# A change to a kernel

A Trainium2 kernel in raw Bass for eight cores. Each change is traced through the code before it is run; then its result is given, and at the end why.

## The inputs

From the reference program:

~~~python
kernel_name = 'mk_metaformer_d2_conv_nchw128_8f74b1'
~~~

The reference program's inputs, by name, type and shape, before any split over the cores:

~~~text
x: float32 [16, 128, 28, 28]
L0_conv_W: float32 [128, 128, 3, 3]
L0_ffn_sigma: float32 [16]
L0_ffn_phi: float32 [4096, 16]
L0_ffn_M_u: float32 [4, 3, 128, 128]
L0_ffn_M_phi_plus: float32 [4, 16, 128, 128]
L0_ffn_M_phi_minus: float32 [4, 16, 128, 128]
L0_ffn_log_weights: float32 [4]
L0_ffn_gumbel: float32 [4]
L1_conv_weights: float32 [128, 128, 3, 3]
L1_conv_bias: float32 [128]
L1_ffn_gate_w: float32 [64, 128]
L1_ffn_gate_b: float32 [64]
L1_ffn_weight1: float32 [64, 129, 512]
L1_ffn_weight2: float32 [64, 513, 128]
~~~

## The kernel

This version passes the check below. Parts that the changes do not touch are left out, as marked.

~~~python
from contextlib import ExitStack
import concourse.bass as bass
from concourse import mybir
F32 = mybir.dt.float32
BF16 = mybir.dt.bfloat16
ALU = mybir.AluOpType
ACT = mybir.ActivationFunctionType
AX_X = mybir.AxisListType.X
CORES = 8
IMAGES = 16
B, C, H, W = IMAGES // CORES, 128, 28, 28
T = H * W
HALF = T // 2
ROWS = H // 2
# ... lines 15 to 18 left out
RG = 32
HOLD_START, HOLD_NORM, HOLD_MAX, HOLD_TURN = 9, 4, 17, 5
STRIPS = 4
STRIP = HALF // STRIPS
GROUPS = 4
PER_GROUP = C // GROUPS
SLOT_SETS = 4
N_OPT, K_F, N_LAG = 4, 16, 3
FRACS = (1, 2, 4, 8)
NF = T // 2
PT, PN = 98, T // 2 // 98
SLOTS = 128 // K_F
MAT_PART = (0, 1, 2, 0, 1, 2, 0, 1)
HAT_PART = (0, 0, 0, 1, 1, 1, 2, 2)
# ... lines 33 to 37 left out
QUAD = 4
CHUNK_QUADS = (13, 12, 12, 12, 13, 12, 12, 12)
# ... lines 40 to 44 left out
YR = 2 * B * 2 * QUAD
E, HID, O = 64, 512, 128
HC = HID // 128
TT, NT = 112, T // 112
EG = E // GROUPS
TE = 4
TSTEPS = EG // TE
# ... lines 52 to 65 left out
class Tile:
    def __init__(self, j, tap, merged):
# ... lines 68 to 70 left out
        self.cols = slice(int(self.dx == 0), W - int(self.dx == 2))
# ... lines 72 to 82 left out
PIECE_STEPS = STEPS // PIECES
# ... lines 84 to 107 left out
def act_runs():
    on = {(t.j, t.tap, g) for tiles in DISTANCE_STEPS[:PIECE_STEPS] for g, t in enumerate(tiles) if t.on_act}
    runs = []
    for j, tap, g in sorted(on):
        if (j, tap, g - 1) not in on:
# ... lines 113 to 115 left out
            runs.append((j, tap, slice(g, stop)))
    return runs
class Mem:
    def __init__(self, nc, ctx, tag):
        self.nc, self.ctx, self.tag = nc, ctx, tag
    def sb(self, name, shape, dt=F32, side="left"):
        return self.ctx.enter_context(self.nc.sbuf_tensor(f"{self.tag}_{name}", shape, dt, side=side))
# ... lines 123 to 128 left out
    def sems(self, names):
        return [self.sem(s) for s in names.split()]
def cols(h):
    return slice(h * HALF, (h + 1) * HALF)
def strip(i):
    return slice(i * STRIP, (i + 1) * STRIP)
def grid(ap):
    return ap.rearrange("p (h w) -> p h w", w=W)
def frame_inner(xpad):
    def inner(q):
        b, h = divmod(q, 2)
        return xpad[:, b, 1 + ROWS * h:1 + ROWS * (h + 1), 1:W + 1]
    return inner
def quarter(x, first=0):
    def at(q):
        b, h = divmod(q, 2)
        return x[:, b, first + h * HALF:first + (h + 1) * HALF]
    return at
def hold_clock(pe, const, bank, n):
    for _ in range(n):
        pe.matmul(bank[:, 0:C], const["mean"][:], const["mean"][:], start=True, stop=True)
class Norm:
    def __init__(self, nc, ctx, tag, const, eps, stat, source, inner, room=None):
        m = Mem(nc, ctx, tag)
        self.const, self.eps, self.stat, self.source, self.inner = const, eps, stat, source, inner
# ... lines 154 to 158 left out
        self.mean_ok, self.centred, self.squared, self.var_ok, self.sd_ok, self.rs_ok, self.spread, self.normed = m.sems(
            "mean_ok centred squared var_ok sd_ok rs_ok spread normed")
    def pe_means(self, pe, image_in=None):
        for q in range(QUARTERS):
            if image_in and q % 2 == 0:
                pe.wait_ge(*image_in[q // 2])
            pe.matmul(self.stat[q][:, 0:HALF], self.const["mean"][:], self.source(q), start=True, stop=True).then_inc(self.mean_ok, 1)
    def pe_variances(self, pe):
        for q in range(QUARTERS):
            pe.wait_ge(self.squared, q + 1)
            for i in range(STRIPS):
                mm = pe.matmul(self.stat[0][RG * q:RG * (q + 1), 0:STRIP], self.const["gather"][:, RG - 1 - i:2 * RG - 1 - i],
                               self.sq[:, q, strip(i)], start=(i == 0), stop=(i == STRIPS - 1))
        mm.then_inc(self.var_ok, 1)
        hold_clock(pe, self.const, self.stat[QUARTERS - 1], HOLD_NORM)
    def pe_spreads(self, pe):
        pe.wait_ge(self.rs_ok, 1)
        for i in range(STRIPS):
            for q in range(QUARTERS):
                rows = slice(RG * q, RG * (q + 1))
                mm = pe.matmul(self.stat[q][:, strip(i)], self.const["spread"][rows, i], self.sd[rows], start=True, stop=True)
                if i == STRIPS - 1:
                    mm.then_inc(self.spread, 1)
# ... lines 182 to 185 left out
    def act_roots(self, act):
        act.wait_ge(self.var_ok, 1)
        act.activation(self.sd, self.stat[0][:, 0:STRIP], ACT.Sqrt, bias=self.const["eps"][:, self.eps:self.eps + 1])\
           .then_inc(self.sd_ok, 1)
    def dve_centre(self, dve):
        for q in range(QUARTERS):
            dve.wait_ge(self.mean_ok, q + 1)
            dve.tensor_tensor(self.inner(q), grid(self.source(q)), grid(self.stat[q][:, 0:HALF]), ALU.subtract).then_inc(self.centred, 1)
    def dve_scale(self, dve):
        for q in range(QUARTERS):
            dve.wait_ge(self.spread, q + 1)
            dve.tensor_tensor(self.inner(q), self.inner(q), grid(self.stat[q][:, 0:HALF]), ALU.mult).then_inc(self.normed, 1)
# ... lines 198 to 200 left out
def layer0_distance(nc, dram, const, gates, x, fp, parts_stored):
    wts, hard, sig = gates["wts"], gates["hard"], gates["sig"]
    with ExitStack() as ctx:
        m = Mem(nc, ctx, "a")
        z = m.sb("z", [128, B, 1 + T + 1])
# ... lines 206 to 209 left out
        signed_sum = m.sb("signed_sum", [128, C])
        edge_sum = m.sb("edge_sum", [RG, C])
        edges = m.sb("edges", [RG, T])
        sides = m.sb("sides", [RG, 4])
        selectors = m.sb("selectors", [128, PER_GROUP * PER_GROUP])
        signed_all = m.sb("signed_all", [128, 1])
        ones = m.sb("ones", [128, C])
        row3 = m.sb("row3", [128, B, T])
        box = m.sb("box", [128, B, T])
        diff = m.sb("diff", [128, SLOT_SETS, GROUPS, B, T])
# ... lines 220 to 225 left out
        phi = m.sb("phi", [PT, 2, PN, RG])
        dft = m.sb("dft", [PT, 2, T])
        norm = Norm(nc, ctx, "an", const, 0, fp, quarter(x), lambda q: grid(quarter(z, 1)(q)))
        strips = dft[:], norm.sq[0:PT].rearrange("p (a h) t -> p a (h t)", a=2)
        acc = m.banks("acc", QUARTERS)
        w_in, ident_in, small_in, cand_in, const_ok, cleared, spread_ok = m.sems(
            "w_in ident_in small_in cand_in const_ok cleared spread_ok")
        x_in = m.sems("x_in0 x_in1")
        step, gate_neg, exp_ok, sig_ok, framed, ones_ok, neg_ok, tables_ok = m.sems(
            "step gate_neg exp_ok sig_ok framed ones_ok neg_ok tables_ok")
        sum_copied, summed, phi_in, signs_ok, constants_ok, constants_taken, act_tile, dve_tile, set_free = m.sems(
            "sum_copied summed phi_in signs_ok constants_ok constants_taken act_tile dve_tile set_free")
        SIGNED, SIGN_SUMS = 1, 2 + GROUPS
        combined, cut = m.sems("combined cut")
        strip_in = m.sems("strip_in0 strip_in1")
        strip_used, edges_ok = m.sems("strip_used edges_ok")
        EDGES_DONE = 9
        block = ctx.enter_context(nc.Block())
        FILTERS = {FILTER_STEP + FILTER_EVERY * i: i for i in range(PN)}
        def image(t):
            return z[:, :, 1:1 + T].rearrange("p b (h w) -> p b h w", w=W)[
# ... lines 247 to 252 left out
        def _(sp):
# ... lines 254 to 257 left out
            sp.dma_start(const["ident"][:], dram["ident"]).then_inc(ident_in, 16)
            sp.dma_start(w[:], dram["w0"]).then_inc(w_in, 16)
            def load_strip(i):
# ... lines 261 to 264 left out
                sp.dma_start(strips[i % 2], dram["dft"][:, :, i]).then_inc(strip_in[i % 2], 16)
            sp.dma_start(phi[:], dram["phi"]).then_inc(phi_in, 16)
            for piece in range(PIECES):
                part = slice(piece * PIECE, (piece + 1) * PIECE)
# ... lines 269 to 271 left out
                if piece == 0:
                    for i in range(PN):
# ... lines 274 to 279 left out
        def _(pool):
            pool.memset(z[:, :, 0:1], 0.0).then_inc(framed, 1)
            pool.memset(z[:, :, T + 1:T + 2], 0.0).then_inc(framed, 1)
# ... lines 283 to 292 left out
        def _(act):
# ... lines 294 to 302 left out
            for n, tiles in enumerate(DISTANCE_STEPS):
                piece, at = divmod(n, PIECE_STEPS)
                if at in CUT_AT:
                    part = CUT_AT[at]
# ... lines 307 to 309 left out
                    act.activation(mpart[:, part], ab[:], ACT.Copy).then_inc(cut, 1)
                if n == SUMS_STEP - 1:
                    act.activation(row3[:], z[:, :, 1:1 + T], ACT.Copy).then_inc(sum_copied, 1)
                if n == SUMS_STEP + 2:
                    act.wait_ge(summed, 2)
                    act.activation(box[:], row3[:], ACT.Copy).then_inc(sum_copied, 1)
# ... lines 316 to 325 left out
        def _(dve):
# ... lines 327 to 331 left out
            dve.memset(const["mean"][:], 1.0 / C).then_inc(const_ok, 1)
            dve.memset(const["eps"][:, 0:1], EPS_C)
            dve.memset(const["eps"][:, 1:2], EPS_T)
            dve.memset(const["gather"][:], 0.0).then_inc(cleared, 1)
            dve.wait_ge(cleared, 1)
            dve.memset(const["gather"][:, RG - 1:RG], 1.0 / C).then_inc(const_ok, 1)
            dve.wait_ge(small_in, 48)
            then(dve.tensor_tensor(soft[:], logw[:], gum[:], ALU.add))
            then(dve.tensor_reduce(col[:, 0:1], soft[:], AX_X, ALU.max))
            dve.tensor_scalar(col[:, 1:2], col[:, 0:1], -1.0, None, ALU.mult).then_inc(gate_neg, 1)
            norm.dve_centre(dve)
            dve.wait_ge(ident_in, 16)
            for q in range(QUARTERS):
                rows = slice(RG * q, RG * (q + 1))
                dve.tensor_copy(const["spread"][rows], const["ident"][rows, RG * q:RG * q + STRIPS, None].to_broadcast([RG, STRIPS, C]))\
                   .then_inc(spread_ok, 1)
            dve.wait_ge(w_in, 16)
            dve.tensor_scalar(neg[:], w[:], -1.0, None, ALU.mult).then_inc(neg_ok, 1)
            norm.dve_invert(dve)
            dve.wait_ge(exp_ok, 1)
            then(dve.tensor_reduce(col[:, 2:3], soft[:], AX_X, ALU.add))
            then(dve.reciprocal(col[:, 3:4], col[:, 2:3]))
            then(dve.tensor_scalar(soft[:], soft[:], col[:, 3:4], None, ALU.mult))
            norm.dve_scale(dve)
            def gate_step(i):
# ... lines 357 to 360 left out
                elif i <= N_OPT:
                    then(dve.tensor_tensor(hard[:, i - 1:i], same[:, i - 1:i], col[:, 5:6], ALU.mult))
                    then(dve.tensor_tensor(col[:, 5:6], col[:, 5:6], hard[:, i - 1:i], ALU.subtract))
                else:
                    then(dve.tensor_tensor(wts[:], hard[:], soft[:], ALU.subtract))
                    then(dve.tensor_tensor(wts[:], wts[:], soft[:], ALU.add))
            def sum_step(i):
                if i < 2:
                    dve.wait_ge(sum_copied, 1)
                    dst = row3[:].rearrange("p b (h w) -> p b h w", w=W)
                    src = z[:, :, 1:1 + T].rearrange("p b (h w) -> p b h w", w=W)
                    to, of = (slice(1, W), slice(0, W - 1)) if i == 0 else (slice(0, W - 1), slice(1, W))
                    to, of = dst[:, :, :, to], src[:, :, :, of]
                else:
                    dve.wait_ge(sum_copied, 2)
                    to, of = (slice(W, T), slice(0, T - W)) if i == 2 else (slice(0, T - W), slice(W, T))
                    to, of = box[:, :, to], row3[:, :, of]
                if i % 2:
                    dve.wait_ge(summed, i)
                dve.tensor_tensor(to, to, of, ALU.add).then_inc(summed, 1)
            def edges_step(i):
                table = edges[:].rearrange("r (h w) -> r h w", w=W)
                taps = const["ident"][0:RG, 0:TAPS].rearrange("r (y x) -> r y x", x=3)
                if i == 0:
                    dve.memset(edges[:], 0.0).then_inc(edges_ok, 1)
                    for k, its in enumerate((taps[:, 0, :], taps[:, 2, :], taps[:, :, 0], taps[:, :, 2])):
                        dve.tensor_reduce(sides[:, k:k + 1], its, AX_X, ALU.add).then_inc(edges_ok, 1)
# ... lines 388 to 395 left out
            def signs_step(g):
                if g == 0:
                    dve.wait_ge(tables_ok, 4)
                    dve.tensor_tensor(signed[:], signed[:], w[:], ALU.mult).then_inc(signs_ok, 1)
                    dve.wait_ge(signs_ok, SIGNED)
                    dve.tensor_scalar(over[:], signed[:], 0.0, None, ALU.max).then_inc(signs_ok, 1)
                dve.tensor_reduce(signed_sum[:, g * PER_GROUP:(g + 1) * PER_GROUP], signed[:, :, :, g], AX_X, ALU.add).then_inc(signs_ok, 1)
            def matrix_step(piece, i):
# ... lines 404 to 408 left out
                if i == 0:
                    v = dve.tensor_scalar(total[:], cand[:, 0], wts[:, 0:1], None, ALU.mult)
                elif i < N_OPT:
                    v = dve.scalar_tensor_tensor(total[:].rearrange("p a c -> p (a c)"), cand[:, i].rearrange("p a c -> p (a c)"),
                                                 wts[:, i:i + 1], total[:].rearrange("p a c -> p (a c)"), ALU.mult, ALU.add)
                elif i == N_OPT:
                    if piece:
                        dve.wait_ge(cut, 3 * piece)
                    dve.tensor_tensor(ab[:, 0], total[:, 0], total[:, 1], ALU.add)
                    v = dve.tensor_tensor(ab[:, 1], total[:, 0], total[:, 1], ALU.subtract)
                else:
                    part = i - N_OPT - 1
                    dve.wait_ge(cut, 3 * piece + part + 1)
                    v = dve.tensor_tensor(ab[:], ab[:], mpart[:, part], ALU.subtract)
# ... lines 423 to 425 left out
            for n, tiles in enumerate(DISTANCE_STEPS):
# ... lines 427 to 432 left out
                for _, g in mine:
# ... lines 434 to 437 left out
                    else:
                        dve.tensor_scalar(tile(n, g), z[:, :, t.dx:t.dx + T], scalar, None, ALU.max).then_inc(dve_tile, 1)
                    done += 1
                    made[g] = done
                for alone, g in mine:
                    if not alone:
# ... lines 444 to 446 left out
                        under = tile(n, g)[:, :, W:T]
                        dve.scalar_tensor_tensor(under, z[:, :, dx:dx + T - W], w[:, t.j, t.merged, g:g + 1], under, ALU.max, ALU.add)\
# ... lines 449 to 458 left out
                if n == EDGES_STEP + 2:
                    dve.wait_ge(constants_ok, 1)
                    dve.tensor_copy(signed_all[:], fp[1][:, 0:1]).then_inc(constants_taken, 1)
                    dve.wait_ge(constants_ok, 2)
                    dve.tensor_copy(edge_sum[:].rearrange("p (g j) -> p j g", g=GROUPS),
                                    fp[2][0:RG, 0:C].rearrange("p (j g) -> p j g", g=GROUPS)).then_inc(constants_taken, 1)
                piece, at = divmod(n, PIECE_STEPS)
                if at in MATRIX_AT:
                    matrix_step(piece, MATRIX_AT[at])
            dve.wait_ge(set_free, STEPS)
            for q in range(1, QUARTERS, 2):
                dve.tensor_scalar(quarter(x)(q), acc[q][:, 0:HALF], signed_all[:, 0:1], None, ALU.add)
        @block.tensor
        def _(pe):
            pe.wait_ge(const_ok, 2)
            hold_clock(pe, const, norm.stat[QUARTERS - 1], HOLD_START)
            norm.pe_means(pe, [(x_in[b], 16) for b in range(B)])
            norm.pe_variances(pe)
            pe.wait_ge(spread_ok, QUARTERS)
            norm.pe_spreads(pe)
            pe.wait_ge(tables_ok, 2)
            acts, dves = 0, 0
            for n, tiles in enumerate(DISTANCE_STEPS):
                if n == EDGES_STEP:
                    pe.wait_ge(ones_ok, 1)
                    pe.wait_ge(signs_ok, SIGN_SUMS)
                    pe.matmul(fp[1][:, 0:1], signed_sum[:], ones[:, 0:1], start=True, stop=True, skip_group_check=True).then_inc(constants_ok, 1)
                    outer = [tap for tap in range(TAPS) if tap != TAPS // 2]
                    for tap in outer:
                        mm = pe.matmul(fp[2][0:RG, 0:C], selectors[:, tap * PER_GROUP:(tap + 1) * PER_GROUP], over[:, :, tap, :],
                                       start=(tap == outer[0]), stop=(tap == outer[-1]), skip_group_check=True)
                    mm.then_inc(constants_ok, 1)
                if n >= EDGES_STEP + 8 and n % 8 == EDGES_STEP % 8 and (n - EDGES_STEP) // 8 - 1 < QUARTERS:
                    q = (n - EDGES_STEP) // 8 - 1
                    b, h = divmod(q, 2)
                    pe.wait_ge(summed, 4)
                    pe.matmul(acc[q][:, 0:HALF], const["ident"][:], quarter(x)(q), start=False, stop=False, skip_group_check=True)
                    pe.matmul(acc[q][:, 0:HALF], ones[:], box[:, b, cols(h)], start=False, stop=False, skip_group_check=True)
                    pe.wait_ge(edges_ok, EDGES_DONE)
                    pe.wait_ge(constants_taken, 2)
                    pe.matmul(acc[q][:, 0:HALF], edge_sum[:], edges[:, cols(h)], start=False, stop=False, skip_group_check=True)
                if n in FILTERS:
                    i = FILTERS[n]
                    pe.wait_ge(phi_in, 16)
                    pe.wait_ge(strip_in[i % 2], 16 * (i // 2 + 1))
                    for g in range(GROUPS):
                        odd, h = divmod(g, 2)
                        mm = pe.matmul(fp[0][RG * g:RG * (g + 1), 0:NF], phi[:, odd, i], strips[i % 2][:, odd, h * NF:(h + 1) * NF],
                                       start=(i == 0), stop=(i == PN - 1), skip_group_check=True)
                    mm.then_inc(strip_used, 1)
                acts += sum(t.on_act for t in tiles)
                dves += sum(not t.on_act for t in tiles) + sum(t.merged is not None for t in tiles)
                pe.wait_ge(act_tile, acts)
                pe.wait_ge(dve_tile, dves)
                for q in range(QUARTERS):
                    b, h = divmod(q, 2)
                    for g, t in enumerate(tiles):
                        r0, r1 = t.rows_of_half(h)
                        at = tile(n, g)[:, b, cols(h)].rearrange("p (h w) -> p h w", w=W)[:, r0:r1, t.cols]
                        to = acc[q][RG * g:RG * (g + 1), 0:HALF].rearrange("p (h w) -> p h w", w=W)[:, r0:r1, t.cols]
                        mm = pe.matmul(to, selectors[:, t.j * PER_GROUP:(t.j + 1) * PER_GROUP], at,
                                       start=(n == 0), stop=(n == STEPS - 1), skip_group_check=True)
                mm.then_inc(set_free, 1)
def chunk_table(tab, n):
    first = sum(CHUNK_QUADS[:n])
    return tab[:, first:first + CHUNK_QUADS[n]]
def spectral_forward(nc, dram, const, gates, sp_, mat, mat_in, tab, tab_out, x, fp, parts_stored):
    PAD = N_LAG - 1
# ... lines 527 to 535 stand in the diff
        hat = m.sb("hat", [128, NF])
        hpart = m.sb("hpart", [128, 3, NF], BF16)
        reach = m.sb("reach", [128, N_OPT])
        turned = m.banks("turned", 2 * B)
        arp = turned
        norm = Norm(nc, ctx, "bn", const, 1, turned, quarter(x), lambda q: grid(quarter(us, PAD)(q)))
# ... lines 542 to 575 stand in the diff
            norm.pe_variances(pe)
            norm.pe_spreads(pe)
# ... lines 578 to 612 stand in the diff
            for part in range(1, 3):
                act.wait_ge(hats_left, part)
                act.activation(hpart[:, part], hat[:], ACT.Copy).then_inc(hats_cut, 1)
# ... lines 616 to 635 stand in the diff
            def then(ins):
                count[0] += 1
                ins.then_inc(step, 1)
                dve.wait_ge(step, count[0])
            dve.tensor_scalar(hat[:], fp[0][:, 0:NF], sig[:, 0:1], None, ALU.mult).then_inc(hat_taken, 1)
            norm.dve_centre(dve)
            for part in range(2):
                dve.wait_ge(hats_cut, part + 1)
                dve.tensor_tensor(hat[:], hat[:], hpart[:, part], ALU.subtract).then_inc(hats_left, 1)
            norm.dve_invert(dve)
            then(dve.memset(sp_["mask"][:], 1.0))
            for i in range(N_OPT):
                v = dve.tensor_reduce(reach[:, i:i + 1], hard[:, 0:i + 1], AX_X, ALU.add)
                if i < N_OPT - 1:
                    v.then_inc(step, 1)
                    count[0] += 1
            then(v)
            norm.dve_scale(dve)
            lo = 0
            for i in reversed(range(N_OPT)):
                hi = T // FRACS[i]
                dve.tensor_scalar(sp_["mask"][:, lo:hi], sp_["mask"][:, lo:hi], reach[:, i:i + 1], None, ALU.mult).then_inc(step, 1)
                count[0] += 1
                lo = hi
            dve.wait_ge(mu_in, 16)
            flat = muw[:].rearrange("p s e -> p (s e)")
            then(dve.tensor_scalar(flat, mu[:, 0].rearrange("p s e -> p (s e)"), wts[:, 0:1], None, ALU.mult))
            for i in range(1, N_OPT):
                v = dve.scalar_tensor_tensor(flat, mu[:, i].rearrange("p s e -> p (s e)"), wts[:, i:i + 1], flat, ALU.mult, ALU.add)
                if i < N_OPT - 1:
                    then(v)
# ... lines 667 to 675 stand in the diff
                dve.tensor_tensor(ar[:, q], arp[q][:, 0:HALF], sp_["mask"][:, cols(h)], ALU.mult).then_inc(ar_masked, 1)
                dve.wait_ge(ar_masked, q + 1)
                dve.tensor_tensor(quarter(x)(q), quarter(x)(q), ar[:, q], ALU.add)
def banks_of(n):
    nq = CHUNK_QUADS[n]
    return [(y, min(GROUPS, nq - GROUPS * y)) for y in range(-(-nq // GROUPS))]
def store_rows(eng, dram, yc, n, y, quads, y_out):
    for f in range(QUAD):
        if quads == 1:
            own = yc[RG * f + f:RG * (f + 1):QUAD, y, 0:C]
        else:
            own = yc[f:RG * quads:QUAD, y, f * C:(f + 1) * C]
        eng.dma_start(dram["yt"][n, y, f, 0:YR // QUAD * quads], own).then_inc(y_out, 16)
def load_rows(eng, dram, ys, n, y_in):
    nq = CHUNK_QUADS[n]
    full = nq // GROUPS
    rows = dram["yt"][n].rearrange("y f (g w r) e -> r (y f g) w e", g=GROUPS, r=2)
    for r in range(2):
        first = r * QUAD * nq
        eng.dma_start(ys[first:first + GROUPS * QUAD * full, n], rows[r, 0:GROUPS * QUAD * full]).then_inc(y_in, 16)
        if nq % GROUPS:
            first += GROUPS * QUAD * full
            eng.dma_start(ys[first:first + QUAD, n], rows[r, GROUPS * QUAD * full::GROUPS]).then_inc(y_in, 16)
def spectral_apply(nc, dram, sp_, mat, mat_in, tab, tab_out, gf1, ys, yc_last, idft, rows_in, late_out, idft_in):
    EQ = 4
    NQ = C // EQ
    GB = 4
    SETS = 2 * CHUNKS
    with ExitStack() as ctx:
        m = Mem(nc, ctx, "bm")
        gf = [m.sb("gf0", [128, 2 * FMAX, C])[:], gf1]
        uc = m.sb("uc", [128, 2, FMAX // QUAD, UC])
        yc = m.sb("yc", [128, YB, 512])
        gp = m.psum("gp", GB)
        yp = m.psum("yp", YB)
        g_made, g_act, g_dve, y_made, y_act, y_dve, applied = m.sems("g_made g_act g_dve y_made y_act y_dve applied")
        uc_in = m.sems("uc_in0 uc_in1")
        uc_copied = m.sem("uc_copied")
        y_out = [m.sem(f"y_out{y}") for y in range(YB)]
        block = ctx.enter_context(nc.Block())
        SPLIT = (1, 3)
        def pieces(n):
            out = []
            for y, quads in banks_of(n):
                for ri in range(2):
                    if quads < GROUPS:
                        out.append((y, quads, ri, slice(0, C), NQ))
                        continue
                    parts = 2 if 2 * y + ri in SPLIT else 1
                    for h in range(parts):
                        out.append((y, quads, ri, slice(h * 512 // parts, (h + 1) * 512 // parts), GB * (len(out) + 1)))
            return out
        def by_column(odd, nf):
            return gf[odd].rearrange("p f e -> p (f e)")[:, 0:2 * nf * C].rearrange("p (e f) -> p e f", f=2 * nf)
        def uses(n, y):
            return sum(1 for i in range(n) if GROUPS * y < CHUNK_QUADS[i])
        def copies(n, y):
            return sum(uses(n, b) for b in range(y % 2, YB, 2)) + y // 2 + 1
        def gather_rows(eng, group):
            for n in ROW_GROUPS[group]:
                for y, _ in banks_of(n):
                    eng.wait_ge(y_out[y], 16 * QUAD * (uses(n, y) + 1))
                load_rows(eng, dram, ys, n, rows_in[group])
        @block.sync
        def _(sp):
            def load_table(n):
# ... lines 742 to 755 left out
            for half, chunks in enumerate((slice(0, CHUNKS // 2), slice(CHUNKS // 2, CHUNKS))):
                sp.dma_start(idft[:, chunks], dram["idft"][:, chunks]).then_inc(idft_in[half], 16)
# ... lines 758 to 764 left out
        def _(pe):
            def make(s, q):
                n, odd = divmod(s, 2)
                nf, f0 = QUAD * CHUNK_QUADS[n], chunk_start(n)
                if s < 2 and q == 0:
                    pe.wait_ge(mat_in[odd], 16 * SLOTS)
# ... lines 771 to 773 left out
                for e in range(EQ):
                    mm = pe.matmul(gp[:, q % GB, e * 2 * nf:(e + 1) * 2 * nf], mat[:, odd, q * EQ + e],
                                   sp_["hats"][:, odd].rearrange("p (r f) -> p r f", r=2)[:, :, f0:f0 + nf],
                                   start=True, stop=True)
                mm.then_inc(g_made, 1)
            def apply(s, y, quads, ri, columns):
                n, odd = divmod(s, 2)
                nf = QUAD * CHUNK_QUADS[n]
                table = uc[:, n % 2].rearrange("c q (t s) -> c q t s", t=2)
                matrices = by_column(odd, nf)
                first, last = columns.start == 0, quads == 1 or columns.stop == 512
                if y == 0 and ri == 0 and first:
# ... lines 786 to 789 left out
                    elif odd == 0:
                        pe.wait_ge(uc_in[n % 2], 16 * (n // 2))
                if odd == 0 and ri == 0 and first and uses(n, y):
                    before = max(i for i in range(n) if GROUPS * y < CHUNK_QUADS[i])
                    pe.wait_ge(y_dve if y % 2 else y_act, copies(before, y))
                for g in range(GROUPS):
                    quad = GROUPS * y + (0 if quads == 1 else g)
                    f = ri * nf + QUAD * quad
                    own = slice(f + g, f + g + 1) if quads == 1 else slice(f, f + QUAD)
                    wide = own.stop - own.start
                    mm = pe.matmul(yp[RG * g:RG * (g + 1), y, columns], table[:, quad, ri, YR // 2 * odd:YR // 2 * odd + YR],
                                   matrices[:, columns.start // wide:columns.stop // wide, own],
                                   start=(odd == 0 and ri == 0), stop=(odd == 1 and ri == 1 and last))
                if ri == 1 and last:
                    if (y, quads) == banks_of(n)[-1]:
                        mm.then_inc(applied, 1)
                    elif odd:
                        mm.then_inc(y_made, 1)
# ... lines 808 to 816 left out
        def take(eng, copy, mine, g_taken, y_taken):
            def matrices(s, q):
                n, odd = divmod(s, 2)
                nf = QUAD * CHUNK_QUADS[n]
                if q == mine:
                    if s == 1:
                        eng.wait_ge(tab_out, 16 * (CHUNKS - 2))
                        eng.wait_ge(uc_copied, 2)
                    if s >= 2:
                        eng.wait_ge(applied, s - 1)
                eng.wait_ge(g_made, s * NQ + q + 1)
                out = by_column(odd, nf)[:, q * EQ:(q + 1) * EQ]
                copy(out, gp[:, q % GB, 0:EQ * 2 * nf].rearrange("p (e f) -> p e f", e=EQ)).then_inc(g_taken, 1)
            def results(n, y, quads):
                last = n == CHUNKS - 1
                if last:
                    eng.wait_ge(g_made, (SETS - 1) * NQ)
                elif uses(n, y):
                    eng.wait_ge(y_out[y], 16 * QUAD * uses(n, y))
                banks = banks_of(n)
                if (y, quads) == banks[-1]:
                    eng.wait_ge(applied, 2 * n + 2)
                else:
                    eng.wait_ge(y_made, sum(len(banks_of(i)) - 1 for i in range(n)) + y + 1)
                wide = 1 if quads == 1 else QUAD
                to, of = (t[:, y, 0:wide * C] for t in (yc_last if last else yc, yp))
                copy(to.rearrange("p (f e) -> p f e", f=wide), of.rearrange("p (e f) -> p f e", f=wide)).then_inc(y_taken, 1)
            for q in range(mine, NQ, 2):
                matrices(0, q)
            for s in range(SETS):
                n, odd = divmod(s, 2)
                mine_left = [(y, quads) for y, quads in banks_of(n) if odd and y % 2 == mine]
# ... lines 849 to 856 left out
        def _(act):
            take(act, lambda o, i: act.activation(o, i, ACT.Copy), 0, g_act, y_act)
# ... lines 859 to 861 left out
def load_experts(eng, dram, w1, w1_in, loads, first=0):
    for i in loads:
        to, of = ((i - n) * W1_STEP for n in (first, 0))
        eng.dma_start(w1[:, to:to + W1_STEP], dram["w1"][:, of:of + W1_STEP]).then_inc(w1_in[i], 16)
def inverse_and_conv(nc, dram, const, mask, x, ys, yc_last, idft, part, rows_in, late_out, idft_in, room, gate, gate_in,
                     w1a, w1b, w1_in, w2a, w2_in):
    with ExitStack() as ctx:
        m = Mem(nc, ctx, "cc")
        xpad = m.sb("xpad", [128, B, HP, WP])
        w = m.sb("w", [128, TAPS, C])
        bias = m.sb("bias", [128, 1])
        inv = m.banks("inv", 2 * B)
        norm = Norm(nc, ctx, "cn", const, 0, m.banks("stat", QUARTERS), quarter(x), frame_inner(xpad), room)
        acc = inv
        inv_ok, masked, last_out, restored, conv_ok, w_in, framed = m.sems("inv_ok masked last_out restored conv_ok w_in framed")
# ... lines 877 to 881 left out
        def _(sp):
            sp.wait_ge(late_out, 16 * QUAD * len(banks_of(last - 1)))
# ... lines 884 to 886 left out
            sp.wait_ge(last_out, 16 * QUAD * len(banks_of(last)))
# ... lines 888 to 903 left out
        def _(pe):
            def back(k, p, n):
                used = 2 * QUAD * CHUNK_QUADS[n]
                return pe.matmul(inv[2 * k + p][:, 0:HALF], ys[0:used, n, B * p + k], idft[0:used, n, p],
                                 start=(n == 0), stop=(n == last))
            for group, chunks in enumerate(ROW_GROUPS):
                pe.wait_ge(rows_in[group], 16 * sum(loads(n) for n in chunks))
                for n in chunks:
                    pe.wait_ge(idft_in[n // (CHUNKS // 2)], 16)
                    for k in range(B):
                        for p in range(2):
                            mm = back(k, p, n)
                            if n == last:
                                mm.then_inc(inv_ok, 1)
# ... lines 918 to 922 left out
            for q in range(QUARTERS):
                b, h = divmod(q, 2)
                pe.wait_ge(norm.normed, 2 * b + 2)
                for tap in range(TAPS):
                    dy, dx = divmod(tap, 3)
                    r0 = h * ROWS + dy
                    mm = pe.matmul(acc[q][:, 0:HALF], w[:, tap], xpad[:, b, r0:r0 + ROWS, dx:dx + W],
                                   start=(tap == 0), stop=(tap == TAPS - 1))
                mm.then_inc(conv_ok, 1)
# ... lines 932 to 936 left out
        def _(dve):
            for k in range(B):
                for p in range(2):
                    dve.wait_ge(inv_ok, 2 * k + p + 1)
                    dve.tensor_tensor(part[:, 2 * k + p], inv[2 * k + p][:, 0:HALF], mask[:, p:T:2], ALU.mult).then_inc(masked, 1)
                for p in range(2):
                    dve.wait_ge(masked, 2 * k + p + 1)
                    dve.tensor_tensor(x[:, k, p:T:2], x[:, k, p:T:2], part[:, 2 * k + p], ALU.add).then_inc(restored, 1)
# ... lines 945 to 948 left out
            for q in range(QUARTERS):
                dve.wait_ge(conv_ok, q + 1)
                dve.scalar_tensor_tensor(quarter(x)(q), acc[q][:, 0:HALF], bias[:, 0:1], quarter(x)(q), ALU.add, ALU.add)
def layer1_route(nc, dram, const, x, probs, px, room, gate, gate_in, w2b, w2_in):
    with ExitStack() as ctx:
        m = Mem(nc, ctx, "cr")
        z = m.sb("z", [128, B, T])
        zt = m.sb("zt", [TT, B, NT, C])
# ... lines 957 to 959 left out
        turned = m.psum("turned", 4)
# ... lines 961 to 963 left out
        norm = Norm(nc, ctx, "ctn", const, 1, [turned[:, q] for q in range(QUARTERS)], quarter(x), lambda q: grid(quarter(z)(q)), room)
        lg, rest = (norm.sq.rearrange("p q t -> p (q t)")[:, i * T:(i + 1) * T] for i in range(2))
        pt = z[0:TT].rearrange("p b t -> p (b t)")[:, 0:NT * B * E].rearrange("p (i e) -> p i e", i=NT)
        logits_ok, biased, neg_ok, exp_ok, step, kept = m.sems("logits_ok biased neg_ok exp_ok step kept")
        turn_ok, turn_taken, summed, px_zero = m.sems("turn_ok turn_taken summed px_zero")
# ... lines 969 to 977 left out
        def _(pool):
            pool.wait_ge(kept, 1)
            pool.memset(px[:], 0.0).then_inc(px_zero, 1)
        @block.tensor
        def _(pe):
# ... lines 983 to 987 left out
            for h in range(2):
                for k in range(B):
                    mm = pe.matmul(lgp[h][E * k:E * (k + 1), 0:HALF], gw, z[:, k, cols(h)], start=True, stop=True)
                mm.then_inc(logits_ok, 1)
            def turn(banks, source):
                for i in range(NT):
                    mm = pe.transpose(turned[0:TT, banks + i // 4, (i % 4) * C:(i % 4 + 1) * C], source[:, i * TT:(i + 1) * TT],
                                      const["ident"][:])
                mm.then_inc(turn_ok, 1)
            for k in range(B):
                turn(2 * k, z[:, k])
            hold_clock(pe, const, sum_p, HOLD_MAX)
            pe.wait_ge(kept, 1)
            pe.wait_ge(turn_taken, 1)
            turn(0, pr[:])
            hold_clock(pe, const, sum_p, HOLD_TURN)
            pe.wait_ge(turn_taken, 3)
            for k in range(B):
                for i in range(NT):
                    mm = pe.matmul(sum_p[:, E * k:E * (k + 1)], zt[:, k, i], pt[:, i, E * k:E * (k + 1)],
                                   start=(i == 0), stop=(i == NT - 1))
            mm.then_inc(summed, 1)
        @block.scalar
        def _(act):
# ... lines 1012 to 1018 left out
            def take(dst, banks, n):
                act.wait_ge(turn_ok, n)
                act.activation(dst[:, 0:4].rearrange("p i c -> p (i c)"), turned[0:TT, banks], ACT.Copy)
                act.activation(dst[:, 4:NT].rearrange("p i c -> p (i c)"), turned[0:TT, banks + 1, 0:(NT - 4) * C], ACT.Copy)\
                   .then_inc(turn_taken, 1)
# ... lines 1024 to 1029 left out
        def _(dve):
# ... lines 1031 to 1040 left out
            dve.tensor_scalar(col[:, 1:2], col[:, 0:1], -1.0, None, ALU.mult).then_inc(neg_ok, 1)
            dve.wait_ge(exp_ok, 1)
            then(dve.reciprocal(col[:, 3:4], col[:, 2:3]))
            then(dve.tensor_scalar(pr[:], pr[:], col[:, 3:4], None, ALU.mult))
# ... lines 1045 to 1048 left out
            dve.tensor_tensor(pr[:], pr[:], rest, ALU.subtract).then_inc(kept, 1)
            dve.wait_ge(summed, 1)
            dve.wait_ge(px_zero, 1)
            for k in range(B):
                dve.tensor_copy(px[:].rearrange("p g e c -> p g (e c)")[:, :, k:k + (EG - 1) * (RG + B) + 1:RG + B],
                                sum_p[:, E * k:E * (k + 1)].rearrange("p (g e) -> p g e", g=GROUPS))
def layer1_experts(nc, dram, const, px, w1a, w1b, w1_in, w2a, w2b, w2_in, probs, x):
    SHIFT = TE * (TSTEPS - 1)
# ... lines 1057 to 1059 left out
    with ExitStack() as ctx:
# ... lines 1061 to 1064 left out
        ht = m.sb("ht", [128, 2, HC, 128 + RG])
# ... lines 1066 to 1071 left out
        b1_in, b2_in, biased, gelu_ok, turn_ok, ht_ok, ht_pad, out_ok, eo_ok, picked, et_ok, sum_ok, added, out = m.sems(
            "b1_in b2_in biased gelu_ok turn_ok ht_ok ht_pad out_ok eo_ok picked et_ok sum_ok added out")
        w1_used, pick_zero, pick_ok = m.sems("w1_used pick_zero pick_ok")
# ... lines 1075 to 1085 left out
        def store(eng, first):
            for q in range(first, QUARTERS, 2):
                eng.wait_ge(added, q + 1)
                eng.dma_start(quarter(dram["out"])(q), quarter(x)(q)).then_inc(out, 16)
# ... lines 1090 to 1104 left out
        def _(pool):
            pool.memset(ht[:, :, :, 128:128 + RG], 0.0).then_inc(ht_pad, 1)
            pool.memset(pick[:], 0.0).then_inc(pick_zero, 1)
            pool.wait_ge(pick_zero, 1)
            for e in range(TE):
                pool.tensor_copy(pick[:, e, SHIFT:].rearrange("p (k g i) -> p k g i", k=B, g=GROUPS)[:, :, :, e],
                                 const["ident"][:].rearrange("p (g i k) -> p k g i", g=GROUPS, k=B)[:, :, :, e]).then_inc(pick_ok, 1)
        @block.tensor
        def _(pe):
            def turn(half):
                pe.wait_ge(gelu_ok, half + 1)
                if half:
                    pe.wait_ge(ht_ok, half)
                for c in range(HC):
                    mm = pe.transpose(tp[:, c * 128:(c + 1) * 128], hid[:, c:HID:HC], const["ident"][:])
                mm.then_inc(turn_ok, 1)
            def own_rows(t):
# ... lines 1122 to 1124 left out
                for e in range(TE):
                    first = SHIFT - TE * t
                    mm = pe.matmul(et_p[:, 0:O], pick[:, e, first:first + B * E], eo[:, t, e * O:(e + 1) * O],
                                   start=(t == 0 and e == 0), stop=(t == TSTEPS - 1 and e == TE - 1))
                if t == TSTEPS - 1:
                    mm.then_inc(picked, 1)
            for e in range(EG):
# ... lines 1132 to 1135 left out
                w1, at = (w1a, e) if e < W1_PARTS[0] else (w1b, e - W1_PARTS[0])
                half, i = divmod(e, EG // 2)
                for g in range(GROUPS):
                    mm = pe.matmul(hp[half][RG * g:RG * (g + 1), :], px[:, g, e], w1[:, at, g], start=(i == 0), stop=(i == EG // 2 - 1))
                if e % W1_STEP == W1_STEP - 1:
                    mm.then_inc(w1_used, 1)
            pe.wait_ge(ht_pad, 1)
            for t in range(TSTEPS):
                half = t // (TSTEPS // 2)
                if t == 1:
                    turn(1)
                pe.wait_ge(ht_ok, half + 1)
                for c in range(HC):
                    weights, there, count = w2(W2_LOADS * t + c // HALF_C, c % HALF_C)
                    pe.wait_ge(there, count)
                    for g in range(GROUPS):
                        first = RG * g + B * TE * t
                        mm = pe.matmul(op[t][RG * g:RG * (g + 1), :], ht[:, half, c, first:first + RG], weights[:, g],
                                       start=(c == 0), stop=(c == HC - 1))
                mm.then_inc(out_ok, 1)
# ... lines 1156 to 1164 left out
        def _(act):
            for half in range(2):
                act.wait_ge(biased, half + 1)
                act.activation(hid[:], hid[:], ACT.Gelu).then_inc(gelu_ok, 1)
                act.wait_ge(turn_ok, half + 1)
                act.activation(ht[:, half, :, 0:128], tp[:].rearrange("p (c k) -> p c k", c=HC), ACT.Copy).then_inc(ht_ok, 1)
            store(act, 1)
        @block.vector
        def _(dve):
            dve.wait_ge(b1_in, 16)
            for half in range(2):
                dve.wait_ge(w1_used, (half + 1) * EG // 2 // W1_STEP)
                if half:
                    dve.wait_ge(turn_ok, half)
                dve.tensor_tensor(hid[:], hp[half][:], b1[:], ALU.add).then_inc(biased, 1)
# ... lines 1180 to 1184 left out
            dve.tensor_tensor(et[:], et_p[:, 0:O], b2[:], ALU.add).then_inc(et_ok, 1)
            for q in range(QUARTERS):
                dve.wait_ge(sum_ok, q + 1)
                dve.tensor_tensor(quarter(x)(q), acc[q][:, 0:HALF], quarter(x)(q), ALU.add).then_inc(added, 1)
def build(nc, dram):
    with ExitStack() as ctx:
        m = Mem(nc, ctx, "k")
        spread = m.sb("spread", [128, QUARTERS * STRIPS, C])[:]
        const = {"ident": m.sb("ident", [128, 128]), "mean": m.sb("mean", [128, 128]), "eps": m.sb("eps", [128, 2]),
                 "gather": m.sb("gather", [128, 2 * RG - 1]), "spread": spread[:, 0:STRIPS]}
        x = m.sb("x", [128, B, T])
        parts_stored, late_out = m.sems("parts_stored late_out")
        rows_in = [m.sem(f"rows_in{i}") for i in range(len(ROW_GROUPS))]
        idft_in = m.sems("idft_in0 idft_in1")
        mat_in = m.sems("mat_in0 mat_in1")
# ... lines 1200 to 1208 left out
        even, odd = (mat[:, s].rearrange("p e d -> p (e d)").bitcast(F32) for s in range(2))
# ... lines 1210 to 1215 left out
        with ExitStack() as hats_ctx:
            mh = Mem(nc, hats_ctx, "h")
            sp_ = {"mask": mask, "hats": mh.sb("hats", [128, 2, T], BF16)}
# ... lines 1219 to 1238 left out
def _transform_tables(np):
# ... lines 1240 to 1243 left out
    fwd = np.stack([re, im], axis=1)
    fwd = fwd.reshape(PN, PT, 2, T).transpose(1, 2, 0, 3)
# ... lines 1246 to 1255 left out
def _layouts(np, x, L0_conv_W, L0_ffn_sigma, L0_ffn_phi, L0_ffn_M_u, L0_ffn_M_phi_plus, L0_ffn_M_phi_minus,
             L0_ffn_log_weights, L0_ffn_gumbel, L1_conv_weights, L1_conv_bias, L1_ffn_gate_w, L1_ffn_gate_b,
             L1_ffn_weight1, L1_ffn_weight2):
    dft, idft = _transform_tables(np)
# ... lines 1260 to 1293 left out
    dram = {k: nc.dram_tensor(f"in_{k}", a.shape, F32, kind="ExternalInput").ap() for k, a in shared.items()}
# ... lines 1295 to 1303 left out
~~~

## The check

Each version is built for the chip and then run in the instruction-level simulator with its race detector on. The run must end, and the outputs must be finite and agree with the reference within bounds. A version can fail by a data race, a semaphore race, a deadlock, NaN or inf, wrong values, a read of memory that it has not written, or a refusal by the build. The simulator fills memory that was never written with NaN and refuses most reads of bytes that still belong to an earlier tile.

## Change 1, to the kernel above

~~~diff
--- before.py
+++ after.py
@@ -527,9 +527,10 @@
     wts, hard, sig = gates["wts"], gates["hard"], gates["sig"]
     with ExitStack() as ctx:
         m = Mem(nc, ctx, "bf")
-        dft = m.sb("dft", [PT, 2, PN, T])
+        dft = m.sb("dft", [PT, 2, 2, PN // 2, 2, NF // 2])
         us = m.sb("us", [128, B, PAD + T])
-        ut = m.sb("ut", [PT, B, 2, PN, C])
+        kept = m.sb("kept", [128, B, 2, NF])
+        ut = m.sb("ut", [PT, B, 2, 2, PN // 2, C])
         ar = m.sb("ar", [128, QUARTERS, HALF])
         mu = m.sb("mu", [128, N_OPT, N_LAG, C])
         muw = m.sb("muw", [128, N_LAG, C])
@@ -542,34 +543,45 @@
         fwd = [turned, fp]
         dft_in, mu_in, hat_taken, hats_cut, hats_left, hats_stored, hats_in, step, muw_ok = m.sems(
             "dft_in mu_in hat_taken hats_cut hats_left hats_stored hats_in step muw_ok")
-        turn_ok, turn_taken, ar_ok, ar_masked, fwd_ok, re_ok, im_ok, padded = m.sems(
-            "turn_ok turn_taken ar_ok ar_masked fwd_ok re_ok im_ok padded")
+        turn_ok, turn_taken, ar_ok, ar_masked, fwd_ok, kept_ok, sums_ok, table_ok, padded = m.sems(
+            "turn_ok turn_taken ar_ok ar_masked fwd_ok kept_ok sums_ok table_ok padded")
         block = ctx.enter_context(nc.Block())
         def columns(k, p, ri, by_i):
             at = tab[:].rearrange("c q (t s b r f) -> c q f t s b r", t=2, s=3, b=B, r=2)[:, :, :, by_i]
             return at[:, :, :, 0:3:2, k, ri] if p == 0 else at[:, :, :, 1:2, k, ri]
-        def bank(k, p, ri):
-            src = fwd[k][2 * p + ri][:, 0:NF].rearrange("c (q f) -> c q f", f=QUAD)
-            return src[:, :, :, None].to_broadcast([128, NF // QUAD, QUAD, 2 if p == 0 else 1])
+        LOW, HIGH = slice(0, NF // QUAD // 2), slice(NF // QUAD // 2, NF // QUAD)
+        def half(k, p, s, ri, flipped):
+            src = (fwd[k][2 * p + 1] if s else kept[:, k, p])[:, ri * NF // 2:(ri + 1) * NF // 2]
+            src = (src[:, ::-1] if flipped else src).rearrange("c (q f) -> c q f", f=QUAD)
+            return src[:, :, :, None].to_broadcast([128, NF // QUAD // 2, QUAD, 2 if p == 0 else 1])
+        def rows_of(i):
+            return slice(PT // 2 * (i % 2), PT // 2 * (i % 2 + 1))
+        def load_transform(eng, p):
+            for i in range(PN):
+                for s in range(2):
+                    eng.dma_start(dft[rows_of(i), p, s, i // 2], dram["dft"][s::2, p, i].rearrange("j (r f) -> j r f", r=2)[:, :, 0:NF // 2])\
+                       .then_inc(dft_in, 16)
         def load_matrices(eng, odd, s):
             eng.dma_start(mat[s:128:SLOTS, odd].rearrange("k (q e) d -> k q (e d)", q=SLOTS),
                           dram["mat_parts"][:, :, MAT_PART[s], odd].rearrange("q k c -> k q c")).then_inc(mat_in[odd], 16)
         @block.sync
         def _(sp):
+            load_transform(sp, 0)
             sp.dma_start(mu[:], dram["mu"]).then_inc(mu_in, 16)
-            sp.dma_start(dft[:], dram["dft"]).then_inc(dft_in, 16)
-            for s in range(SLOTS // 2):
-                load_matrices(sp, 0, s)
-            for s in range(SLOTS // 2):
-                load_matrices(sp, 1, s)
-                load_matrices(sp, 1, s + SLOTS // 2)
-            sp.wait_ge(re_ok, 2 * B)
-            sp.wait_ge(im_ok, 2 * B)
+            for odd in range(2):
+                for s in range(SLOTS // 2 + 2 * odd):
+                    load_matrices(sp, odd, s)
+            sp.wait_ge(table_ok, 2 * B)
             for n in range(2, CHUNKS):
                 sp.dma_start(dram["utab"][n, :, 0:CHUNK_QUADS[n]], chunk_table(tab, n)).then_inc(tab_out, 16)
         @block.gpsimd
         def _(pool):
             pool.memset(us[:, :, 0:PAD], 0.0).then_inc(padded, 1)
+            pool.wait_ge(hats_stored, 16)
+            parts = dram["hat_parts"].rearrange("(g r) h f -> h r g f", r=RG)
+            for s in range(SLOTS):
+                pool.dma_start(sp_["hats"][s:128:SLOTS].rearrange("k a (h f) -> k (a h) f", h=2), parts[HAT_PART[s], 0:K_F]).then_inc(hats_in, 16)
+            pool.wait_ge(hats_in, 16 * SLOTS)
         @block.tensor
         def _(pe):
             norm.pe_means(pe)
@@ -578,35 +590,35 @@
             pe.wait_ge(padded, 1)
             for k in range(B):
                 pe.wait_ge(norm.normed, QUARTERS)
-                for odd in range(2):
-                    for i in range(PN):
-                        first = PAD + odd + 2 * PT * i
-                        mm = pe.transpose(turned[2 * k + odd][0:PT, i * C:(i + 1) * C], us[:, k, first:first + 2 * PT - 1:2],
-                                          const["ident"][:])
+                for p in range(2):
+                    for s in range(2):
+                        for c in range(PN // 2):
+                            first = PAD + 4 * PT * c + 2 * s + p
+                            at = (2 * s + c) * C
+                            mm = pe.transpose(turned[2 * k + p][0:PT, at:at + C], us[:, k, first:first + 4 * PT - 3:4], const["ident"][:])
                     mm.then_inc(turn_ok, 1)
             pe.wait_ge(turn_taken, 2 * B)
-            pe.wait_ge(dft_in, 16)
+            pe.wait_ge(dft_in, 16 * 4 * PN)
             for k in range(B):
                 if k == 1:
                     pe.wait_ge(hat_taken, 1)
                 for p in range(2):
-                    for ri in range(2):
-                        for i in range(PN):
-                            mm = pe.matmul(fwd[k][2 * p + ri][:, 0:NF], ut[:, k, p, i], dft[:, p, i, ri * NF:(ri + 1) * NF],
-                                           start=(i == 0), stop=(i == PN - 1))
-                        mm.then_inc(fwd_ok, 1)
+                    for s in range(2):
+                        for c in range(PN // 2):
+                            mm = pe.matmul(fwd[k][2 * p + s][:, 0:NF], ut[:, k, p, s, c], dft[:, p, s, c].rearrange("t r f -> t (r f)"),
+                                           start=(c == 0), stop=(c == PN // 2 - 1))
+                    mm.then_inc(fwd_ok, 1)
             pe.wait_ge(muw_ok, 1)
             for q in range(QUARTERS):
                 k, h = divmod(q, 2)
-                pe.wait_ge(im_ok if q % 2 else re_ok, q // 2 + 1)
+                pe.wait_ge(sums_ok, q // 2 + 1)
                 for s in range(N_LAG):
                     mm = pe.matmul(arp[q][:, 0:HALF], muw[:, s, :], us[:, k, PAD - s + h * HALF:PAD - s + (h + 1) * HALF],
                                    start=(s == 0), stop=(s == N_LAG - 1))
                 mm.then_inc(ar_ok, 1)
         @block.scalar
         def _(act):
-            for s in range(SLOTS // 2, SLOTS):
-                load_matrices(act, 0, s)
+            load_transform(act, 1)
             act.wait_ge(hat_taken, 1)
             act.activation(hpart[:, 0], hat[:], ACT.Copy).then_inc(hats_cut, 1)
             norm.act_squares(act)
@@ -616,20 +628,22 @@
             norm.act_roots(act)
             act.wait_ge(hats_cut, 3)
             act.dma_start(dram["hat_parts"], hpart[:]).then_inc(hats_stored, 16)
+            for s in range(SLOTS // 2, SLOTS):
+                load_matrices(act, 0, s)
             for n in range(2 * B):
-                k, odd = divmod(n, 2)
+                k, p = divmod(n, 2)
                 act.wait_ge(turn_ok, n + 1)
-                act.activation(ut[:, k, odd].rearrange("p i c -> p (i c)"), turned[n][0:PT, :], ACT.Copy).then_inc(turn_taken, 1)
-            act.wait_ge(hats_stored, 16)
-            parts = dram["hat_parts"].rearrange("(g r) h f -> h r g f", r=RG)
-            for s in range(SLOTS):
-                act.dma_start(sp_["hats"][s:128:SLOTS].rearrange("k a (h f) -> k (a h) f", h=2), parts[HAT_PART[s], 0:K_F]).then_inc(hats_in, 16)
+                act.activation(ut[:, k, p].rearrange("t s i c -> t (s i c)"), turned[n][0:PT, :], ACT.Copy).then_inc(turn_taken, 1)
+            for s in range(SLOTS - 2, SLOTS):
+                load_matrices(act, 1, s)
             for k in range(B):
                 for p in range(2):
-                    act.wait_ge(fwd_ok, 4 * k + 2 * p + 1)
-                    act.activation(columns(k, p, 0, 0), bank(k, p, 0), ACT.Copy)
-                    act.activation(columns(k, p, 1, 1), bank(k, p, 0), ACT.Copy).then_inc(re_ok, 1)
-            act.wait_ge(hats_in, 16 * SLOTS)
+                    act.wait_ge(fwd_ok, 2 * k + p + 1)
+                    act.activation(kept[:, k, p], fwd[k][2 * p][:, 0:NF], ACT.Copy).then_inc(kept_ok, 1)
+                for p in range(2):
+                    act.wait_ge(sums_ok, 2 * k + p + 1)
+                    act.activation(columns(k, p, 1, 1), columns(k, p, 0, 0), ACT.Copy)
+                    act.activation(columns(k, p, 0, 1), columns(k, p, 1, 0), ACT.Copy, scale=-1.0).then_inc(table_ok, 1)
         @block.vector
         def _(dve):
             count = [0]
@@ -667,9 +681,16 @@
             v.then_inc(muw_ok, 1)
             for k in range(B):
                 for p in range(2):
-                    dve.wait_ge(fwd_ok, 4 * k + 2 * p + 2)
-                    dve.tensor_copy(columns(k, p, 1, 0), bank(k, p, 1))
-                    dve.tensor_scalar(columns(k, p, 0, 1), bank(k, p, 1), -1.0, None, ALU.mult).then_inc(im_ok, 1)
+                    dve.wait_ge(kept_ok, 2 * k + p + 1)
+                    for ri in range(2):
+                        to = columns(k, p, ri, 0)
+                        dve.tensor_tensor(to[:, LOW], half(k, p, 0, ri, False), half(k, p, 1, ri, False), ALU.add)
+                        if p == 0 and ri == 0:
+                            first, less = half(k, p, 0, 0, True), half(k, p, 1, 0, True)
+                        else:
+                            first, less = (half(k, p, s, 1 if p == 0 else 1 - ri, True) for s in (1, 0))
+                        v = dve.tensor_tensor(to[:, HIGH], first, less, ALU.subtract)
+                    v.then_inc(sums_ok, 1)
             for q in range(QUARTERS):
                 k, h = divmod(q, 2)
                 dve.wait_ge(ar_ok, q + 1)
~~~

### Trace

1. Hunks in order.
 - Allocation: `dft` becomes `[PT, 2, 2, PN // 2, 2, NF // 2]`, `kept` is new, and `ut` is reshaped at equal size.
 - Semaphores: `re_ok`, `im_ok` give way to `kept_ok`, `sums_ok`, `table_ok`.
 - Helpers: `bank` is replaced by `half`, with `LOW`/`HIGH`, `rows_of` and `load_transform`.
 - SP: transform p=0, `mu`, matrix loads redistributed, wait on `table_ok`.
 - Pool: takes over the `hats` loads.
 - PE: transposes split by p, s, c; the forward matmuls cover half the frequencies; the AR wait changes.
 - ACT: loads p=1, copies `kept`, mirrors the table.
 - DVE: adds and subtracts into `tab`.

2. Space. Old `dft` was 2·4·784·4 = 25088 B per partition. New is 2·2·2·2·196·4 = 12544 B. `kept` adds 2·2·392·4 = 6272 B. `ut` keeps 2·2·4·128 floats. Net growth is −6272 B.

3. Transform rows. DRAM row pt of block i, parity p, is time t = 196i + 2pt + p, from `fwd.reshape(PN, PT, 2, T).transpose(1, 2, 0, 3)`. The load takes `[s::2, p, i]`, 49 rows pt = 2j+s, into rows `49*(i%2)+j` of c = i//2. For i=0, s=0 that is rows 0–48, c=0; i=1 gives rows 49–97, c=0; i=3 gives rows 49–97, c=1. Hence t = 4(98c+row) + 2s + p. Source `[49, 2, 196]` equals the destination shape.

4. Transposed rows. `first = PAD + 4*PT*c + 2*s + p`, step 4, span 389, gives 98 samples. The largest index is PAD+392+3+388 = PAD+783, the end of `us`. Row r holds t = 4(98c+r)+2s+p, matching step 3. Columns `(2*s + c) * C` end at 512, one full bank. `turn_ok` increments once per p, four in all; ACT waits n+1 with n = 2k+p, and its flattening (s i c) matches.

5. Do the transform loads meet their wait? There are 8 DMAs on SP and 8 on ACT, 16 each: 256. `pe.wait_ge(dft_in, 16 * 4 * PN)` is 16·4·4 = 256, the full total, so no partial sum from two queues can satisfy it.

6. Matrix loads. SP issues odd=0 slots 0–3 and odd=1 slots 0–5. ACT issues odd=0 slots 4–7 and odd=1 slots 6–7. Each `mat_in[odd]` reaches 128, which `16 * SLOTS` in the apply block asks for. No slot is loaded twice.

7. Hats on Pool. `pool.wait_ge(hats_stored, 16)` follows the ACT store of `hpart`, so the DRAM read waits for the full count. That matters because the Trainium skill's DMA page says queue placement does not order dependent DMAs. The final `hats_in` wait at 128 moves with the loads, so the block still cannot end before they land. Both sides are `[16, 4, 392]` BF16 with no cast.

8. Forward matmuls. lhsT is `[98,128]` and rhs `[98,392]`, flattened contiguously, into one bank per (k,p,s); start at c=0, stop at c=1. k=0 writes `turned[0..3]` after `turn_taken` 4, so the transposed values have been copied out. k=1 writes `fp` after `hat_taken`. `fwd_ok` rises to 4; ACT asks 1, 2, then 3, 4.

9. PSUM access. ACT reads bank 2p into `kept`. DVE, after `kept_ok`, reads bank 2p+1 only. Both banks finished before `fwd_ok` for that p, so the DVE read is ordered through ACT. Does any DVE operation take two PSUM inputs? `half` with s=0 returns `kept`, with s=1 returns PSUM. LOW uses s=0 and s=1; HIGH uses either order of the same two. There is one PSUM input each time, which the PSUM rule permits.

10. Removed `re_ok`/`im_ok` and the AR overwrite. For q=0,1 PE waits `sums_ok` ≥ 1: banks `turned[0]` and `turned[1]` are those of k=0, p=0, read by ACT before `kept_ok` and by DVE before `sums_ok`. For q=2,3 it waits 2, covering `turned[2]`, `turned[3]`. k=1 lies in `fp`. No pending reader remains at any overwrite.

11. Cycle check. DVE produces `muw_ok` before the sums, needing only `mu_in` and earlier work. PE issues all forward matmuls before waiting on it. ACT copies `kept` for both p of k=0, then waits for sums 1, 2; DVE needs only kept 1, 2 for those. k=1 repeats with 3, 4. DVE reaches its `ar_ok` loop after all four sums, and PE's AR needs only sums 1 and 2. SP's `table_ok` target 4 is met by ACT. No cycle forms.

12. Table values. `columns(k,p,ri,0)` is `[128,98,4,2 or 1]`; LOW and HIGH are 49 quads each. Reversal maps f to 391−f. With angles 2π(f+½)/1568 and phase e^{−iθt}, the reflected angle is π/2−θ, giving a factor (−1)^s(−i)^p on the conjugate. For p=0: Re0−Re1 and Im1−Im0. For p=1: Im1−Im0 and Re1−Re0. The code has the first case explicitly, then s order (1, 0) with component 1 for p=0 and `1 - ri` for p=1. All four agree. The lines fixing the actual angles and the sign of `im` are left out; the reflection rests on that convention.

13. Mirror. The old table had columns(1,1)=Re and columns(0,1)=−Im. ACT copies columns(0,0) to (1,1) and −columns(1,0) to (0,1), after `sums_ok`. The same four fields are filled. Only the last of DVE's four operations carries the increment; ScalarE and VectorE queues are strict FIFO, and the increment sits on the last operation itself.

14. Operand form. The DVE patterns have three free dimensions (q, f, s), as a three-pattern `tensor_tensor` takes. Reversed operands have steps −4 and −1 and a zero step for the broadcast; the VectorE mode conditions mention step −1 as ordinary. Whether the builder slices `[:, ::-1]` is not shown. All operands start at partition 0, so quadrants agree.

15. Weighing. No count, bank or shape disagrees. The riskiest new access is the AR matmul over banks just summed; `pe.wait_ge(sums_ok, q // 2 + 1)` closes it. Residual risk is the reversed view at build and the unseen table convention. The forecast is a pass.

Verdict before the run: it passes the check (chance of passing: 82 in 100).

### Result

The version passed the check. It also gave the right result on a Trainium2 chip.

## Why change 1 passed

A near version read memory that it had not written, or went out of bounds:

~~~text
RuntimeError: Attempt to read data for sbuf tensor h_gf1 (id: 46) accessed memory that's potentially conflicting with
  - a_diff (line 122, 
~~~

From that version to this one:

~~~diff
--- before.py
+++ after.py
@@ -644,5 +644,5 @@
                     act.wait_ge(sums_ok, 2 * k + p + 1)
                     act.activation(columns(k, p, 1, 1), columns(k, p, 0, 0), ACT.Copy)
-                    act.activation(columns(k, p, 1, 0), columns(k, p, 0, 1), ACT.Copy, scale=-1.0).then_inc(table_ok, 1)
+                    act.activation(columns(k, p, 0, 1), columns(k, p, 1, 0), ACT.Copy, scale=-1.0).then_inc(table_ok, 1)
         @block.vector
         def _(dve):
~~~

The place where the near version broke is the mirror at the end of ACT's loop. DVE now writes only the fields with last argument 0: `to = columns(k, p, ri, 0)` for `ri` 0 and 1, in its `LOW` and `HIGH` parts of 49 quads each. The fields `columns(k, p, 1, 1)` and `columns(k, p, 0, 1)` have no other printed writer than ACT.

ACT must therefore read the 0 fields and write the 1 fields. `act.activation(columns(k, p, 0, 1), columns(k, p, 1, 0), ACT.Copy, scale=-1.0)` does so, behind `act.wait_ge(sums_ok, 2 * k + p + 1)`, and DVE raises `sums_ok` on the last of its four operations.

The near version swaps the operands. It reads `columns(k, p, 0, 1)`, which no instruction had written, and would overwrite the sums in `columns(k, p, 1, 0)`. The run stopped at a read of `h_gf1` whose bytes still conflicted with `a_diff`, a buffer of the earlier block. That `tab` lies in `h_gf1` is likely; its allocation is left out, and the message does not name the instruction. The rule comes from the check: most reads of bytes that still belong to an earlier tile are refused.

The trace in hindsight. The forecast was right. Step 13 decided this place: it set the old four fields beside the new writers and had ACT copy "columns(0,0) to (1,1) and −columns(1,0) to (0,1), after `sums_ok`", and the near version reverses the second of these two copies. Step 12 rested on left-out lines for the angles and the sign of `im`; the pass shows the reflection agrees with the reference within bounds. Step 14's doubt over `[:, ::-1]` is settled: the build took it, and the chip gave the right result. Step 15 named the AR matmul as riskiest; its line closes it, and the near version failed at the mirror instead.

To carry over. When a change derives some fields of a table from others in place, list which fields the producer now writes, and check that each derived copy reads one of those and writes one of the rest.
